# A change to a kernel

A Trainium2 kernel in Tile. Each change is traced through the code before it is run; then its result is given, and at the end why.

## The inputs

From the reference program:

~~~python
kernel_name = 'mk_seq_preln_d4_jaxref_r8_f404c4'
~~~

The reference program's inputs, by name, type and shape:

~~~text
L0_attn_x: float32 [8, 512, 128]
L0_attn_Wq: float32 [128, 128]
L0_attn_gq: float32 [128]
L0_attn_bq: float32 [128]
L0_attn_Wk: float32 [128, 128]
L0_attn_gk: float32 [128]
L0_attn_bk: float32 [128]
L0_attn_Wv: float32 [128, 128]
L0_attn_gv: float32 [128]
L0_attn_bv: float32 [128]
L0_attn_Wp: float32 [128, 128]
L0_attn_bp: float32 [128]
L0_ffn_Wm: float32 [128, 128]
L0_ffn_bm: float32 [128]
L0_ffn_expert_emb: float32 [16, 16]
L0_ffn_W1: float32 [16, 16, 64]
L0_ffn_b1: float32 [16, 64]
L0_ffn_W2: float32 [16, 64, 16]
L0_ffn_b2: float32 [16, 16]
L0_ffn_Wo: float32 [128, 128]
L0_ffn_bo: float32 [128]
L1_attn_w_qkv: float32 [384, 128]
L1_attn_w_out: float32 [128, 128]
L1_ffn_index_b: int32 [256]
L1_ffn_index_t: int32 [256]
L1_ffn_sw1: float32 [64, 128]
L1_ffn_sb1: float32 [64]
L1_ffn_sw2: float32 [64, 128]
L1_ffn_sb2: float32 [64]
L1_ffn_sw3: float32 [128, 64]
L1_ffn_sb3: float32 [128]
L1_ffn_s_ln_g: float32 [64]
L1_ffn_s_ln_b: float32 [64]
L1_ffn_sg_w: float32 [1, 128]
L1_ffn_sg_b: float32 [1]
L1_ffn_eg_w: float32 [8, 128]
L1_ffn_eg_b: float32 [8]
L1_ffn_exp_bias: float32 [8]
L1_ffn_ew1: float32 [8, 64, 128]
L1_ffn_eb1: float32 [8, 64]
L1_ffn_ew2: float32 [8, 64, 128]
L1_ffn_eb2: float32 [8, 64]
L1_ffn_ew3: float32 [8, 128, 64]
L1_ffn_eb3: float32 [8, 128]
L1_ffn_sel_ln_g: float32 [64]
L1_ffn_sel_ln_b: float32 [64]
L2_attn_q_w: float32 [16, 64, 128]
L2_attn_q_b: float32 [16, 1, 64]
L2_attn_k_w: float32 [16, 64, 128]
L2_attn_k_b: float32 [16, 1, 64]
L2_attn_v_w: float32 [16, 64, 128]
L2_attn_v_b: float32 [16, 1, 64]
L2_attn_l_w: float32 [128, 1024]
L2_attn_l_b: float32 [1, 128]
L2_ffn_expert_weights: float32 [1024, 2]
L2_ffn_expert_indices: int32 [1024, 2]
L2_ffn_w1_A: float32 [512, 128]
L2_ffn_w1_B: float32 [512, 512]
L2_ffn_w2_A: float32 [512, 512]
L2_ffn_w2_B: float32 [512, 128]
L3_attn_W1: float32 [128, 128]
L3_attn_W2: float32 [128, 128]
L3_attn_bias: float32 [128]
L3_attn_embeddings_table: float32 [21, 128]
L3_ffn_w_gate: float32 [352, 128]
L3_ffn_w_up: float32 [352, 128]
L3_ffn_w_down: float32 [128, 352]
~~~

## The kernel

This version passes the check below. Parts that the changes do not touch are left out, as marked.

~~~python
from contextlib import ExitStack, contextmanager
import numpy as np
import concourse.bacc as bacc
import concourse.bass as bass
import concourse.tile as tile
from concourse import mybir
from concourse.bass_utils import run_bass_kernel_spmd
F32 = mybir.dt.float32
I32 = mybir.dt.int32
U32 = mybir.dt.uint32
AF = mybir.ActivationFunctionType
ALU = mybir.AluOpType
AX = mybir.AxisListType
P = 128
D = 128
NB = 8
TB = 512
J = TB // P
NT = NB * J
EPS = 1e-5
def _constants():
    p = np.arange(P)
# ... lines 23 to 50 stand in the diff
        "wv": w["L0_attn_Wv"].T,
        "wp": w["L0_attn_Wp"].T,
        "gamma": np.stack([w["L0_attn_gq"], w["L0_attn_gk"], w["L0_attn_gv"]], 1),
        "beta": np.stack([w["L0_attn_bq"], w["L0_attn_bk"], w["L0_attn_bv"]], 1),
    }
    blobs["f0"] = {
        "wm": w["L0_ffn_Wm"],
        "bm": w["L0_ffn_bm"][:, None],
        "emb": np.tile(w["L0_ffn_expert_emb"], (8, 1)),
        "w1": np.tile(w["L0_ffn_W1"].transpose(1, 0, 2).reshape(16, 1024), (8, 1)),
        "b1": np.tile(w["L0_ffn_b1"].T, (2, 1)),
        "w2": np.tile(w["L0_ffn_W2"].transpose(1, 0, 2).reshape(64, 256), (2, 1)),
        "b2": np.tile(w["L0_ffn_b2"], (8, 1)),
        "wo": w["L0_ffn_Wo"],
    }
    pad = np.zeros((64, D), np.float32)
# ... lines 67 to 79 left out
    blobs["a2"] = {
        "q": w["L2_attn_q_w"].reshape(1024, D).T,
        "k": w["L2_attn_k_w"].reshape(1024, D).T,
        "v": w["L2_attn_v_w"].reshape(1024, D).T,
        "qb": w["L2_attn_q_b"].reshape(8, P).T,
        "kb": w["L2_attn_k_b"].reshape(8, P).T,
        "l": _rows(w["L2_attn_l_w"].T),
    }
    blobs["f2"] = {
        "w1a": w["L2_ffn_w1_A"].T,
# ... lines 90 to 102 stand in the diff
    }
    blobs["rows"] = {
        "sb12": np.concatenate([w["L1_ffn_sb1"], w["L1_ffn_sb2"]])[None, :],
        "gates": np.concatenate([w["L1_ffn_eg_b"], w["L1_ffn_sg_b"]])[None, :],
        "eb1": w["L1_ffn_eb1"].reshape(1, 512),
        "eb2": w["L1_ffn_eb2"].reshape(1, 512),
    }
    blobs["bc"] = {
# ... lines 111 to 122 left out
    for blob, parts in blobs.items():
        at, spans[blob] = 0, {}
# ... lines 125 to 129 left out
def body(ctx, tc, dram, spans, x_in, ib, it, ic, ei, out):
    nc = tc.nc
    const = ctx.enter_context(tc.tile_pool(name="const", bufs=1))
    resid = ctx.enter_context(tc.tile_pool(name="resid", bufs=1))
    stat = ctx.enter_context(tc.tile_pool(name="stat", bufs=3))
    norm = ctx.enter_context(tc.tile_pool(name="norm", bufs=2))
    banks = {}
    @contextmanager
    def psum(tags):
        with tc.tile_pool(name="psum", bufs=1, space=bass.MemoryType.PSUM) as pool:
            banks.update(pool=pool, tags=tags)
            yield
    def bank2():
        return banks["pool"].tile([P, 2, TB], F32, tag="two", name="ps2", bufs=banks["tags"]["two"])
    def bank3():
# ... lines 145 to 177 stand in the diff
    half = const.tile([P, 64], F32, tag="half", name="half")
    nc.vector.memset(half, -0.5)
    turn = [0]
    def evacuate(dst, src):
        turn[0] ^= 1
        if turn[0]:
            nc.scalar.copy(dst, src)
        else:
            nc.vector.tensor_copy(dst, src)
    def rstd_(t, var):
        nc.gpsimd.tensor_scalar(t, var, EPS, None, ALU.add)
        nc.gpsimd.tensor_tensor(t, t, half[:, : t.shape[-1]], ALU.pow)
    def normed(b, bias=None):
        s6 = stat.tile([P, J, 6], F32, tag="s6", name="s6")
        mv = stat.tile([P, J, 2], F32, tag="mv", name="mv")
        rs = stat.tile([P, J], F32, tag="rs", name="rs")
# ... lines 194 to 198 left out
        xn = norm.tile([P, J, D], F32, tag="xn", name="xn")
# ... lines 200 to 208 left out
    def ln_block(b, xt=None, bias=None):
        xn = normed(b, bias)
        ps = bank()
        for j in range(J):
            nc.tensor.transpose(ps[:, j * P : (j + 1) * P], xn[:, j, :], ident)
        if xt is None:
            xt = norm.tile([P, TB], F32, tag="xt", name="xt")
        evacuate(xt, ps)
        return xn, xt
    def mm(out_, lhs, rhs, start=True, stop=True):
        nc.tensor.matmul(out_, lhs, rhs, start=start, stop=stop)
    def by_token(terms, bias, width=D, tiles=J):
        ps = bank()
        pv = ps[:, : tiles * width].rearrange("p (j n) -> p j n", j=tiles)
        n = len(terms)
        for j in range(tiles):
            for i, (lhs, rhs) in enumerate(terms):
                last = bias is None and j == tiles - 1 and i == n - 1
                mm(pv[:, j, :], lhs(j), rhs, start=(j == 0 and i == 0), stop=last)
        if bias is not None:
            mm(pv, ones, bias.unsqueeze(1).to_broadcast([1, tiles, width]), start=False, stop=True)
        return pv
    def add_to_residual(b, pv):
        nc.vector.tensor_tensor(x[b], x[b], pv, ALU.add)
    def cols(t, j):
        return t[:, j * P : (j + 1) * P]
    def l0_attn():
        with tc.tile_pool(name="a0", bufs=2) as wp, tc.tile_pool(name="a0h", bufs=1) as hp:
# ... lines 237 to 249 left out
            sc = hp.tile([P, 3], F32, tag="sc", name="sc")
# ... lines 251 to 285 left out
    def l0_ffn():
        with ExitStack() as st:
            once = st.enter_context(tc.tile_pool(name="f0c", bufs=1))
            gp = tc.tile_pool(name="f0g", bufs=2)
            w1 = once.tile([P, 16, 2, 64], F32, tag="w1", name="w1")
            w2 = once.tile([P, 16, 2, 16], F32, tag="w2", name="w2")
# ... lines 292 to 316 left out
            acc = once.tile([P, NB, TB], F32, tag="acc", name="acc")
# ... lines 318 to 322 left out
            def route(b, wp):
# ... lines 324 to 359 left out
                two = bank2()
                for j in range(J):
                    nc.tensor.transpose(cols(two[:, 0, :], j), both_f[:, j, :], ident)
                g = wp.tile([P, TB], F32, tag="g", name="g")
                evacuate(g, two[:, 0, :])
                nc.sync.dma_start(gates[b], g)
                mm(two[:, 1, :], b2_f, g)
                evacuate(acc[:, b, :], two[:, 1, :])
            with psum({"two": 3, "one": 2}), gp as wp:
                for b in range(NB):
                    route(b, wp)
# ... lines 371 to 382 stand in the diff
                hm = wp.tile([P, 4, TB], F32, tag="hm", name="hm", bufs=3)
                p1, p3 = bank("first"), bank3()
                for i in (1, 2, 3, 0):
                    r = slice(32 * i, 32 * (i + 1))
                    mm(
                        p3[:, i - 1, :] if i else p1,
                        w1[r, e, :, :].rearrange("p a i -> p (a i)"),
                        h[r, b, :],
                    )
                bias = f0["b1"][:, e : e + 1]
# ... lines 393 to 395 left out
            def second_half(b, e, hm, gs):
                po = bank()
                for i in range(4):
                    mm(
                        po[32 * i : 32 * (i + 1), :],
                        w2[:, e, :, :].rearrange("p a o -> p (a o)"),
                        hm[:, i, :],
                    )
                pr = wp.tile([P, TB], F32, tag="pr", name="pr")
                nc.vector.tensor_tensor(pr, po, gs, ALU.mult)
                nc.gpsimd.tensor_tensor(acc[:, b, :], acc[:, b, :], pr, ALU.add)
            def finish(b):
                terms = [(lambda j: acc[:, b, j * P : (j + 1) * P], f0["wo"])]
                add_to_residual(b, by_token(terms, None))
            units = [(b, e) for b in range(NB) for e in range(16)]
# ... lines 411 to 419 stand in the diff
                    if n < len(units):
                        hms[n] = first_half(*units[n])
                    if n < 2:
# ... lines 423 to 431 stand in the diff
    def l1_attn():
        with tc.tile_pool(name="a1", bufs=2) as wp:
            def feature_map(dst, src, shape):
                ex = wp.tile(shape, F32, tag=f"ex{len(shape)}", name="ex")
                re = wp.tile(shape, F32, tag=f"re{len(shape)}", name="re")
                nc.scalar.activation(ex, src, AF.Exp)
                nc.scalar.activation(re, src, AF.Relu)
                nc.vector.scalar_tensor_tensor(dst, ex, 1.0, re, ALU.min, ALU.add)
            for b in range(NB):
                _, xt = ln_block(b)
# ... lines 442 to 474 left out
    def l1_ffn():
        with ExitStack() as st:
# ... lines 477 to 495 left out
            def gated(dst, xt, tiles):
                pv = by_token([(lambda j: cols(xt, j), l1["sw12"])], rows["sb12"], tiles=tiles)
                s = wp.tile([P, J, 64], F32, tag="silu", name="silu")
                nc.scalar.activation(s[:, :tiles, :], pv[:, :, :64], AF.Silu)
                nc.vector.tensor_tensor(dst, s[:, :tiles, :], pv[:, :, 64:], ALU.mult)
# ... lines 501 to 516 left out
            one = once.tile([P, 2, 8], F32, tag="one", name="one")
# ... lines 518 to 537 left out
                at = wp.tile([P, 8], U32, tag="at", name="at")
# ... lines 539 to 631 left out
            for b in range(NB):
# ... lines 633 to 643 left out
                pc = by_token([(lambda j, m=m: cols(put[:, m, :], j), val[:, m, :]) for m in range(2)], None)
                for j in range(J):
                    t = b * J + j
                    for src, by in ((pv, rest), (pc, inv)):
                        nc.vector.scalar_tensor_tensor(
                            x[b][:, j, :],
                            src[:, j, :],
                            by[:, t : t + 1],
                            x[b][:, j, :],
# ... lines 653 to 674 stand in the diff
                    pq, pk = bank(), bank()
                    mm(pq, cols(a2["q"], cc), xts[b])
                    mm(pk, cols(a2["k"], cc), xts[b])
                    q = wp.tile([P, TB], F32, tag="q", name="q", bufs=3)
                    k = wp.tile([P, TB], F32, tag="k", name="k", bufs=3)
                    nc.scalar.activation(q, pq, AF.Identity, bias=qb[:, cc : cc + 1], scale=0.125)
# ... lines 681 to 718 stand in the diff
            def context(n):
                ex, sm, vs = exs.pop(n)
                ps = bank("c")
                for kt in range(J):
                    for i in range(2):
# ... lines 724 to 730 stand in the diff
                ct = wp.tile([P, TB], F32, tag="ct", name="ct")
                nc.scalar.copy(ct, ps)
                return ct
            def output(n, ct):
                b, cc = divmod(n, 8)
                if cc == 0:
                    outs[b] = bank("o")
                for j in range(J):
                    mm(
                        cols(outs[b], j),
                        cols(ct, j),
                        cols(a2["l"], cc),
                        start=(cc == 0 and j == 0),
                        stop=(cc == 7 and j == J - 1),
# ... lines 745 to 967 stand in the diff
    arrays["x"] = np.ascontiguousarray(w["L0_attn_x"].reshape(NT * P, D))
    arrays["ib"] = np.ascontiguousarray(w["L1_ffn_index_b"].reshape(1, 256))
    arrays["it"] = np.ascontiguousarray(w["L1_ffn_index_t"].reshape(1, 256))
    by_row = np.stack([w["L1_ffn_index_b"], w["L1_ffn_index_t"]]).reshape(2, 2, P)
    arrays["ic"] = np.ascontiguousarray(by_row.transpose(2, 0, 1))
    arrays["ei"] = np.ascontiguousarray(
        w["L2_ffn_expert_indices"].reshape(8, P, 2).transpose(1, 0, 2)
    )
# ... lines 976 to 988 left out
~~~

## The check

Each version is built for the chip and then run in the instruction-level simulator with its race detector on. The run must end, and the outputs must be finite and agree with the reference within bounds. A version can fail by a data race, a semaphore race, a deadlock, NaN or inf, wrong values, a read of memory that it has not written, or a refusal by the build. The simulator fills memory that was never written with NaN and refuses most reads of bytes that still belong to an earlier tile. Tile gives a tile its slot at its first write; tiles of one tag take their slots in the order in which the code first writes them, while other ready work may be reordered; a deadlock over slots is found when the kernel is built. The race detector takes semaphore waits and drains, with what follows from them, as order. Queue order serves between TensorE's matmuls and transposes, except in the row-tile case below; on another engine it does not order a compute instruction's write after an earlier compute instruction's read, whatever the distance. It also counts as data races, when nothing orders them, two engines on one PSUM bank and 32-partition quadrant, reads included; two matmuls from different row tiles of one tiling mode into one bank and quadrant; and two Pool instructions in which different Q7 cores both read or both write the same 16 partitions, the cores being counted from each operand's start partition. A wait on an engine's compute instruction covers its earlier compute instructions. Most reads of SBUF or PSUM bytes last written under another tensor's name are refused, padding included.

## Change 1, to the kernel above

~~~diff
--- before.py
+++ after.py
@@ -23,28 +23,25 @@
     ident = np.eye(P)
     mask8 = p[:, None] // 8 == p[None, :] // 8
     mask16 = p[:, None] // 16 == p[None, :] // 16
-    expand = np.zeros((P, 4, P))
-    for e in range(8):
-        expand[e, e // 2, (e % 2) * 64 : (e % 2 + 1) * 64] = 1.0
     parts = {
         "ident": ident,
         "mask8": mask8,
         "mask16": mask16,
-        "eq16": p[:, None] % 16 == np.arange(16)[None, :],
         "half16": (p[:, None] // 16) % 2 == np.arange(2)[None, :],
         "half64": p[:, None] // 64 == np.arange(2)[None, :],
         "rank16": np.broadcast_to(16.0 - np.arange(16), (P, 16)),
         "iota512": np.broadcast_to(np.arange(512), (P, 512)),
         "iota8": np.broadcast_to(np.arange(8), (P, 8)),
         "token": np.arange(NT)[None, :] * P + p[:, None],
-        "expand": expand.reshape(P, 4 * P),
     }
     return {k: np.asarray(v, np.float32) for k, v in parts.items()}
 def _rows(a, chunk=P):
     k = a.shape[0] // chunk
     return a.reshape(k, chunk, a.shape[1]).transpose(1, 0, 2).reshape(chunk, k * a.shape[1])
 def _layout(w):
-    blobs = {"c": _constants()}
+    parts = _constants()
+    late = ("ident", "iota8")
+    blobs = {"c": {k: parts.pop(k) for k in late}, "ce": parts}
     blobs["a0"] = {
         "wq": w["L0_attn_Wq"].T,
         "wk": w["L0_attn_Wk"].T,
@@ -90,13 +87,15 @@
         "w1b": _rows(w["L2_ffn_w1_B"]),
         "w2a": _rows(w["L2_ffn_w2_A"].T),
         "w2b": _rows(w["L2_ffn_w2_B"]),
-        "ew": w["L2_ffn_expert_weights"].reshape(8, P, 2).transpose(1, 0, 2).reshape(P, 16),
     }
     pad3 = np.zeros((32, D), np.float32)
     blobs["l3"] = {
         "w1": w["L3_attn_W1"],
         "w2": w["L3_attn_W2"],
         "taps": w["L3_attn_embeddings_table"].T,
+    }
+    blobs["l3w"] = {
+        "ew": w["L2_ffn_expert_weights"].reshape(8, P, 2).transpose(1, 0, 2).reshape(P, 16),
         "gate": _rows(np.concatenate([w["L3_ffn_w_gate"], pad3], 0)),
         "up": _rows(np.concatenate([w["L3_ffn_w_up"], pad3], 0)),
         "down": w["L3_ffn_w_down"],
@@ -145,33 +144,37 @@
         return banks["pool"].tile([P, 3, TB], F32, tag="three", name="ps3", bufs=banks["tags"]["three"])
     def bank(tag="one"):
         return banks["pool"].tile([P, TB], F32, tag=tag, name="ps1", bufs=banks["tags"][tag])
-    def load(blob, engine):
+    early = ExitStack()
+    first = early.enter_context(tc.tile_pool(name="first", bufs=1))
+    def load(blob, engine, pool=const):
         rows, cols = dram[blob].shape
-        t = const.tile([rows, cols], F32, tag=f"blob_{blob}", name=f"blob_{blob}")
+        t = pool.tile([rows, cols], F32, tag=f"blob_{blob}", name=f"blob_{blob}")
         engine.dma_start(t, dram[blob])
         return {k: t[:, lo:hi] for k, (lo, hi) in spans[blob].items()}
     x = [resid.tile([P, J, D], F32, tag=f"x{b}", name=f"x{b}") for b in range(NB)]
     c = load("c", nc.scalar)
+    c.update(load("ce", nc.scalar, first))
     for b in range(NB):
         nc.sync.dma_start(x[b], x_in[b * TB : (b + 1) * TB, :].rearrange("(j p) d -> p j d", p=P))
-    a0 = load("a0", nc.scalar)
-    rows = load("rows", nc.scalar)
+    a0 = load("a0", nc.scalar, first)
+    rows = load("rows", nc.scalar, first)
     n_bc = dram["bc"].shape[1]
     bc_t = const.tile([P, n_bc], F32, tag="blob_bc", name="blob_bc")
     nc.sync.dma_start(bc_t, dram["bc"].partition_broadcast(P))
     bc = {k: bc_t[:, lo:hi] for k, (lo, hi) in spans["bc"].items()}
-    f0 = load("f0", nc.scalar)
-    l1 = load("l1", nc.sync)
-    idx_bc = const.tile([P, 2, 256], I32, tag="idx_bc", name="idx_bc")
-    idx_col = const.tile([P, 2, 2], I32, tag="idx_col", name="idx_col")
+    f0 = load("f0", nc.scalar, first)
+    l1 = load("l1", nc.sync, first)
+    idx_bc = first.tile([P, 2, 256], I32, tag="idx_bc", name="idx_bc")
+    idx_col = first.tile([P, 2, 2], I32, tag="idx_col", name="idx_col")
     for k, src in enumerate((ib, it)):
         nc.sync.dma_start(idx_bc[:, k, :], src.partition_broadcast(P))
     nc.sync.dma_start(idx_col, ic)
-    exp_i = const.tile([P, 8, 2], I32, tag="exp_i", name="exp_i")
+    exp_i = first.tile([P, 8, 2], I32, tag="exp_i", name="exp_i")
     nc.sync.dma_start(exp_i, ei)
+    l3 = load("l3", nc.sync)
+    l3w = load("l3w", nc.sync, first)
+    f2 = load("f2", nc.sync)
     a2 = load("a2", nc.sync)
-    f2 = load("f2", nc.sync)
-    l3 = load("l3", nc.sync)
     ident = c["ident"]
     ones = const.tile([1, P], F32, tag="ones", name="ones")
     nc.vector.memset(ones, 1.0)
@@ -371,12 +374,12 @@
             st.enter_context(psum({"three": 2, "first": 1, "one": 1}))
             wp = st.enter_context(tc.tile_pool(name="f0", bufs=2))
             def spread(b, k):
-                gs = wp.tile([P, 4, TB], F32, tag="gs", name="gs", bufs=4)
-                src = gates[b].rearrange("(h k e) t -> k h e t", h=8, k=4)[k]
+                gs = wp.tile([P, 2, TB], F32, tag="gs", name="gs", bufs=6)
+                src = gates[b].rearrange("(h k e) t -> k h e t", h=8, k=8)[k]
                 for hd in range(8):
                     nc.sync.dma_start(
                         gs[16 * hd : 16 * (hd + 1), :, :],
-                        src[hd].unsqueeze(0).to_broadcast([16, 4, TB]),
+                        src[hd].unsqueeze(0).to_broadcast([16, 2, TB]),
                     )
                 return gs
             def first_half(b, e):
@@ -411,9 +414,9 @@
             with tc.manual_schedule():
                 gs = {}
                 def fetch(n):
-                    if n < 4 * NB:
-                        gs[n] = spread(n // 4, n % 4)
-                for n in range(3):
+                    if n < 8 * NB:
+                        gs[n] = spread(n // 8, n % 8)
+                for n in range(5):
                     fetch(n)
                 hms = {}
                 for n in range(len(units) + 2):
@@ -423,9 +426,9 @@
                         continue
                     k = n - 2
                     b, e = units[k]
-                    if k % 4 == 0:
-                        fetch(k // 4 + 3)
-                    second_half(b, e, hms.pop(k), gs[k // 4][:, e % 4, :])
+                    if k % 2 == 0:
+                        fetch(k // 2 + 5)
+                    second_half(b, e, hms.pop(k), gs[k // 2][:, e % 2, :])
                     if e == 2 and b > 0:
                         finish(b - 1)
                 finish(NB - 1)
@@ -653,22 +656,145 @@
                             ALU.mult,
                             ALU.add,
                         )
-    def l2_attn():
-        with tc.tile_pool(name="a2", bufs=2) as wp:
+    I3 = 352
+    chunks = [(0, P), (1, P), (2, I3 - 2 * P)]
+    def fp4_scale(pool, src, blocks):
+        shape = [P, blocks, 16]
+        s3 = src.rearrange("p (n k) -> p n k", k=16)
+        sc = pool.tile([P, blocks], F32, tag=f"fsc{blocks}", name="fsc")
+        rc = pool.tile([P, blocks], F32, tag=f"frc{blocks}", name="frc")
+        a = pool.tile(shape, F32, tag=f"fa{blocks}", name="fa")
+        nc.vector.tensor_reduce(sc, s3, AX.X, ALU.max, apply_absolute_value=True)
+        nc.vector.tensor_scalar(sc, sc, 1.0 / 6.0, 1e-12, ALU.mult, ALU.max)
+        nc.vector.tensor_scalar(rc, sc, 1.0 + 2.0**-22, None, ALU.mult)
+        nc.vector.reciprocal(rc, rc)
+        nc.vector.tensor_tensor(a, s3, rc.unsqueeze(2).to_broadcast(shape), ALU.mult)
+        return sc, a
+    def fp4_round(pool, dst, sc, a, blocks):
+        shape = [P, blocks, 16]
+        m = pool.tile(shape, F32, tag=f"fm{blocks}", name="fm")
+        nc.vector.tensor_scalar(
+            m.bitcast(I32), a.bitcast(I32), 0x7F800000, None, ALU.bitwise_and
+        )
+        nc.vector.tensor_scalar(m, m, 1.0, 1.5 * 2.0**22, ALU.max, ALU.mult)
+        nc.vector.tensor_tensor(a, a, m, ALU.add)
+        nc.vector.tensor_tensor(a, a, m, ALU.subtract)
+        nc.gpsimd.tensor_tensor(
+            dst.rearrange("p (n k) -> p n k", k=16),
+            a,
+            sc.unsqueeze(2).to_broadcast(shape),
+            ALU.mult,
+        )
+    def late_weights():
+        wt = {}
+        with tc.tile_pool(name="lw", bufs=1) as wp:
+            for name in ("gate", "up"):
+                wq = wp.tile([P, 3 * D], F32, tag="wq", name="wq_" + name)
+                fp4_round(wp, wq, *fp4_scale(wp, l3w[name], 24), 24)
+                ps = bank()
+                for i, n in chunks:
+                    nc.tensor.transpose(ps[:, i * P : i * P + n], cols(wq, i)[:n], ident[:n, :n])
+                wt[name] = const.tile([P, I3], F32, tag="wt_" + name, name="wt_" + name)
+                evacuate(wt[name], ps[:, :I3])
+            wq = wp.tile([P, I3], F32, tag="wq", name="wq_down")
+            fp4_round(wp, wq, *fp4_scale(wp, l3w["down"], 22), 22)
+            ps = bank()
+            for i, n in chunks:
+                nc.tensor.transpose(ps[:n, i * P : (i + 1) * P], wq[:, i * P : i * P + n], ident)
+            wt["down"] = const.tile([P, 3, P], F32, tag="wd", name="wd")
+            evacuate(wt["down"][:, :2, :], ps[:, : 2 * P].rearrange("p (i n) -> p i n", i=2))
+            evacuate(wt["down"][:96, 2, :], ps[:96, 2 * P : 3 * P])
+            ef = wp.tile([P, 8, 2], F32, tag="ef", name="ef")
+            nc.vector.tensor_copy(ef, exp_i)
+            ew = l3w["ew"].rearrange("p (t k) -> p t k", t=8)
+            gk = wp.tile([P, 2, 8, 8], F32, tag="gk", name="gk")
+            for t in range(8):
+                for k in range(2):
+                    nc.vector.tensor_scalar(
+                        gk[:, k, t, :],
+                        c["iota8"],
+                        ef[:, t, k : k + 1],
+                        ew[:, t, k : k + 1],
+                        ALU.is_equal,
+                        ALU.mult,
+                    )
+            gate = wp.tile([P, 8, 8], F32, tag="gate", name="gate")
+            nc.vector.tensor_tensor(gate, gk[:, 0, :, :], gk[:, 1, :, :], ALU.add)
+            gates2 = tc.dram_tile([8, 2, TB], F32, name="gates2")
+            for b in range(2):
+                pg = bank()
+                for j in range(J):
+                    nc.tensor.transpose(pg[:8, j * P : (j + 1) * P], gate[:, b * J + j, :], ident)
+                gt = wp.tile([8, TB], F32, tag="gt", name="gt", bufs=2)
+                evacuate(gt, pg[:8, :])
+                nc.sync.dma_start(gates2[:, b, :], gt)
+        return wt, gates2
+    def late(wt, gates2):
+        with tc.tile_pool(name="a2", bufs=2) as wp, tc.tile_pool(name="l3", bufs=1) as lp:
+            N = NB * 8
             qb = wp.tile([P, 8], F32, tag="qb", name="qb", bufs=1)
-            nc.vector.tensor_scalar(qb, a2["qb"], 0.125, None, ALU.mult)
             xts, vs_, qks, exs, outs = {}, {}, {}, {}, {}
-            N = NB * 8
-            def norm_(b):
-                if b < NB:
-                    _, xts[b] = ln_block(b, bias="lb")
-                    vs_[b] = wp.tile([P, J, 1024], F32, tag="v", name="v")
-            def values(b, u):
-                if b < NB:
-                    j, s = u // 2, slice(u % 2 * TB, (u % 2 + 1) * TB)
+            steps = {}
+            def at(frame, hook, *fs):
+                steps.setdefault((frame, hook), []).extend(fs)
+            def hook(frame, kind):
+                for f in steps.pop((frame, kind), ()):
+                    f()
+            def norm_steps(b, dst, bias=None):
+                t = {}
+                def stats():
+                    s6 = stat.tile([P, J, 6], F32, tag="s6", name="s6")
+                    t["mv"] = mv = stat.tile([P, J, 2], F32, tag="mv", name="mv")
+                    t["rs"] = rs = stat.tile([P, J], F32, tag="rs", name="rs")
+                    for j in range(J):
+                        nc.vector.bn_stats(s6[:, j, :], x[b][:, j, :])
+                    for j in range(J):
+                        nc.vector.bn_aggr(mv[:, j, :], s6[:, j, :])
+                    rstd_(rs, mv[:, :, 1])
+                def scale():
+                    mv, rs = t["mv"], t["rs"]
+                    nb = stat.tile([P, J], F32, tag="nb", name="nb")
+                    t["xn"] = xn = norm.tile([P, J, D], F32, tag="xn", name="xn")
+                    nc.vector.scalar_tensor_tensor(nb, mv[:, :, 0], -1.0, rs, ALU.mult, ALU.mult)
+                    for j in range(J):
+                        nc.scalar.activation(
+                            xn[:, j, :],
+                            x[b][:, j, :],
+                            AF.Identity,
+                            bias=nb[:, j : j + 1],
+                            scale=rs[:, j : j + 1],
+                        )
+                    if bias is not None:
+                        nc.gpsimd.tensor_tensor(
+                            x[b], x[b], bc[bias].unsqueeze(1).to_broadcast([P, J, D]), ALU.add
+                        )
+                def turn_():
                     ps = bank()
-                    mm(ps, cols(xts[b], j), a2["v"][:, s])
-                    nc.vector.tensor_tensor(vs_[b][:, j, s], ps, bc["vb"][:, s], ALU.add)
+                    for j in range(J):
+                        nc.tensor.transpose(cols(ps, j), t["xn"][:, j, :], ident)
+                    nc.scalar.copy(dst(), ps)
+                return stats, scale, turn_, t
+            def new_xt(b):
+                def make():
+                    xts[b] = wp.tile([P, TB], F32, tag="xt", name="xt")
+                    return xts[b]
+                return make
+            def values(n):
+                if n < N:
+                    b, cc = divmod(n, 8)
+                    ps = bank()
+                    pv = ps.rearrange("p (j n) -> p j n", j=J)
+                    for j in range(J):
+                        mm(
+                            pv[:, j, :],
+                            cols(xts[b], j),
+                            cols(a2["v"], cc),
+                            start=(j == 0),
+                            stop=(j == J - 1),
+                        )
+                    vs_[n] = v = wp.tile([P, J, P], F32, tag="v", name="v")
+                    bias = cols(bc["vb"], cc).unsqueeze(1).to_broadcast([P, J, P])
+                    nc.vector.tensor_tensor(v, pv, bias, ALU.add)
             def queries(n):
                 if n < N:
                     b, cc = divmod(n, 8)
@@ -681,38 +807,36 @@
                     nc.vector.tensor_scalar(k, pk, a2["kb"][:, cc : cc + 1], None, ALU.add)
                     qks[n] = q, k
             def scores(n, half):
-                b, cc = divmod(n, 8)
                 q, k = qks[n]
                 if half == 0:
-                    ex = wp.tile([P, 2, J, TB], F32, tag="ex", name="ex")
+                    ex = {}
                     sm = wp.tile([P, J, 2], F32, tag="sm", name="sm")
                     vs = wp.tile([P, J, 2, 64], F32, tag="vs", name="vs")
                     exs[n] = ex, sm, vs
                 ex, sm, vs = exs[n]
-                tiles = slice(2 * half, 2 * half + 2)
                 for kt in (2 * half, 2 * half + 1):
                     ps = bank2()
                     for i in range(2):
                         r = slice(64 * i, 64 * (i + 1))
                         mm(ps[:, i, :], k[r, kt * P : (kt + 1) * P], q[r, :])
+                    ex[kt] = wp.tile([P, 2, TB], F32, tag="ex", name="ex", bufs=7)
                     nm = wp.tile([P, 2], F32, tag="nm", name="nm", bufs=4)
                     nc.vector.tensor_reduce(nm, ps, AX.X, ALU.max, negate=True)
                     for i in range(2):
                         nc.scalar.activation(
-                            ex[:, i, kt, :],
+                            ex[kt][:, i, :],
                             ps[:, i, :],
                             AF.Exp,
                             bias=nm[:, i : i + 1],
                             accum_out=sm[:, kt, i : i + 1],
                         )
             def weigh(n, half):
-                b, cc = divmod(n, 8)
                 ex, sm, vs = exs[n]
                 tiles = slice(2 * half, 2 * half + 2)
                 nc.vector.reciprocal(sm[:, tiles, :], sm[:, tiles, :])
                 nc.gpsimd.tensor_tensor(
                     vs[:, tiles, :, :],
-                    vs_[b][:, tiles, cc * P : (cc + 1) * P].rearrange("p j (i n) -> p j i n", i=2),
+                    vs_[n][:, tiles, :].rearrange("p j (i n) -> p j i n", i=2),
                     sm[:, tiles, :].unsqueeze(3).to_broadcast([P, 2, 2, 64]),
                     ALU.mult,
                 )
@@ -724,7 +848,7 @@
                         mm(
                             ps[64 * i : 64 * (i + 1), :],
                             vs[:, kt, i, :],
-                            ex[:, i, kt, :],
+                            ex[kt][:, i, :],
                             start=(kt == 0),
                             stop=(kt == J - 1),
                         )
@@ -745,223 +869,267 @@
                     )
                 if cc == 7:
                     add_to_residual(b, outs[b].rearrange("p (j d) -> p j d", j=J))
-            with tc.manual_schedule():
-                norm_(0)
-                queries(0)
-                queries(1)
-                for u in range(8):
-                    values(0, u)
-                norm_(1)
-                for n in range(N + 1):
-                    b, cc = divmod(n, 8)
-                    if n < N:
-                        scores(n, 0)
-                    ct = context(n - 1) if n > 0 else None
-                    if n < N:
-                        weigh(n, 0)
-                        scores(n, 1)
-                    queries(n + 2)
-                    if n > 0:
-                        output(n - 1, ct)
-                    if n < N:
-                        values(b + 1, cc)
-                        weigh(n, 1)
-                    if cc == 7:
-                        norm_(b + 2)
-    def l2_ffn():
-        with ExitStack() as st:
-            once = st.enter_context(tc.tile_pool(name="f2c", bufs=1))
-            wp = st.enter_context(tc.tile_pool(name="f2", bufs=2))
-            ef = once.tile([P, 8, 2], F32, tag="ef", name="ef")
-            nc.vector.tensor_copy(ef, exp_i)
-            ew = f2["ew"].rearrange("p (t k) -> p t k", t=8)
-            gk = once.tile([P, 2, 8, 8], F32, tag="gk", name="gk")
-            for t in range(8):
-                for k in range(2):
-                    nc.vector.tensor_scalar(
-                        gk[:, k, t, :],
-                        c["iota8"],
-                        ef[:, t, k : k + 1],
-                        ew[:, t, k : k + 1],
-                        ALU.is_equal,
-                        ALU.mult,
-                    )
-            gate = once.tile([P, 8, 8], F32, tag="gate", name="gate")
-            nc.vector.tensor_tensor(gate, gk[:, 0, :, :], gk[:, 1, :, :], ALU.add)
             w1b = f2["w1b"].rearrange("p (c f) -> p c f", c=4)
             w2a = f2["w2a"].rearrange("p (f e) -> p f e", f=4)
-            for b in range(2):
-                pg = bank()
-                for j in range(J):
-                    nc.tensor.transpose(pg[:8, j * P : (j + 1) * P], gate[:, b * J + j, :], ident)
-                gt = wp.tile([8, TB], F32, tag="gt", name="gt")
-                evacuate(gt, pg[:8, :])
-                _, xt = ln_block(b)
-                cg = wp.tile([P, 4, TB], F32, tag="cg", name="cg")
-                for cc in range(4):
+            ges = {}
+            def fetch(b):
+                ges[b] = lp.tile([P, 4, TB], F32, tag="ge", name="ge")
+                for i in range(2):
+                    nc.sync.dma_start(
+                        ges[b][64 * i : 64 * (i + 1), :, :],
+                        gates2.rearrange("(c i) b t -> i b c t", i=2)[i, b]
+                        .unsqueeze(0)
+                        .to_broadcast([64, 4, TB]),
+                    )
+            def experts(b, xt):
+                cg = lp.tile([P, 4, TB], F32, tag="cg", name="cg")
+                hms, pcs = {}, {}
+                def low(cc):
                     pa = bank()
                     mm(pa, cols(f2["w1a"], cc), xt)
-                    a = wp.tile([P, TB], F32, tag="a", name="a")
-                    evacuate(a, pa)
-                    hm = wp.tile([P, 4, 2, TB], F32, tag="hm", name="hm")
-                    for f in range(4):
+                    a = lp.tile([P, TB], F32, tag="lowa", name="lowa", bufs=2)
+                    nc.vector.tensor_copy(a, pa)
+                    return a
+                def up(cc, a, fs):
+                    for f in fs:
+                        hms[cc, f] = wp.tile([P, 2, TB], F32, tag="ex", name="hm", bufs=7)
                         p1 = bank2()
                         for i in range(2):
                             r = slice(64 * i, 64 * (i + 1))
                             mm(p1[:, i, :], w1b[r, cc, f * P : (f + 1) * P], a[r, :])
-                        nc.scalar.activation(hm[:, f, :, :], p1, AF.Gelu)
-                    pc = bank()
-                    for f in range(4):
+                        nc.scalar.activation(hms[cc, f], p1, AF.Gelu)
+                def down(cc, fs):
+                    if fs[0] == 0:
+                        pcs[cc] = bank("c")
+                    for f in fs:
                         for i in range(2):
                             e = 2 * cc + i
                             mm(
-                                pc[64 * i : 64 * (i + 1), :],
+                                pcs[cc][64 * i : 64 * (i + 1), :],
                                 w2a[:, f, e * 64 : (e + 1) * 64],
-                                hm[:, f, i, :],
+                                hms[cc, f][:, i, :],
                                 start=(f == 0),
                                 stop=(f == 3),
                             )
-                    pe = bank()
-                    mm(pe, cols(c["expand"], cc)[:8], gt)
-                    ge = wp.tile([P, TB], F32, tag="ge", name="ge")
-                    evacuate(ge, pe)
-                    nc.vector.tensor_tensor(cg[:, cc, :], pc, ge, ALU.mult)
-                terms = [(lambda j, i=i: cols(cg[:, i, :], j), cols(f2["w2b"], i)) for i in range(4)]
-                add_to_residual(b, by_token(terms, None))
-    def l3_attn():
-        with tc.tile_pool(name="a3", bufs=2) as wp:
-            pad = 20
-            for b in range(NB):
-                xp = wp.tile([P, pad + TB], F32, tag="xp", name="xp")
-                nc.gpsimd.memset(xp[:, :pad], 0.0)
-                ln_block(b, xp[:, pad:], "b3")
-                acc = wp.tile([P, TB], F32, tag="acc", name="acc")
-                nc.vector.tensor_scalar(
-                    acc, xp[:, pad - 1 : pad - 1 + TB], l3["taps"][:, 1:2], None, ALU.mult
-                )
-                for i in range(2, pad + 1):
-                    nc.vector.scalar_tensor_tensor(
-                        acc,
-                        xp[:, pad - i : pad - i + TB],
-                        l3["taps"][:, i : i + 1],
-                        acc,
-                        ALU.mult,
-                        ALU.add,
-                    )
-                terms = [
-                    (lambda j, xp=xp: xp[:, pad + j * P : pad + (j + 1) * P], l3["w1"]),
-                    (lambda j, acc=acc: cols(acc, j), l3["w2"]),
-                ]
-                add_to_residual(b, by_token(terms, None))
-    def fp4(pool, dst, src, blocks):
-        shape = [P, blocks, 16]
-        s3 = src.rearrange("p (n k) -> p n k", k=16)
-        magic = 1.5 * 2.0**22
-        def whole(tag):
-            return pool.tile(shape, F32, tag=f"{tag}{blocks}", name=tag)
-        sc = pool.tile([P, blocks], F32, tag=f"fsc{blocks}", name="fsc")
-        rc = pool.tile([P, blocks], F32, tag=f"frc{blocks}", name="frc")
-        a, m = whole("fa"), whole("fm")
-        nc.vector.tensor_reduce(sc, s3, AX.X, ALU.max, apply_absolute_value=True)
-        nc.vector.tensor_scalar(sc, sc, 1.0 / 6.0, 1e-12, ALU.mult, ALU.max)
-        nc.vector.tensor_scalar(rc, sc, 1.0 + 2.0**-22, None, ALU.mult)
-        nc.vector.reciprocal(rc, rc)
-        nc.vector.tensor_tensor(a, s3, rc.unsqueeze(2).to_broadcast(shape), ALU.mult)
-        nc.vector.tensor_scalar(
-            m.bitcast(I32), a.bitcast(I32), 0x7F800000, None, ALU.bitwise_and
-        )
-        nc.vector.tensor_scalar(m, m, 1.0, magic, ALU.max, ALU.mult)
-        nc.vector.tensor_tensor(a, a, m, ALU.add)
-        nc.vector.tensor_tensor(a, a, m, ALU.subtract)
-        nc.gpsimd.tensor_tensor(
-            dst.rearrange("p (n k) -> p n k", k=16),
-            a,
-            sc.unsqueeze(2).to_broadcast(shape),
-            ALU.mult,
-        )
-    def l3_ffn():
-        with ExitStack() as st:
-            once = st.enter_context(tc.tile_pool(name="f3c", bufs=1))
-            wp = st.enter_context(tc.tile_pool(name="f3", bufs=1))
-            w3 = st.enter_context(tc.tile_pool(name="f3b", bufs=2))
-            I = 352
-            chunks = [(0, P), (1, P), (2, I - 2 * P)]
-            wt = {}
-            for name in ("gate", "up"):
-                wq = once.tile([P, 3 * D], F32, tag="wq_" + name, name="wq_" + name)
-                fp4(wp, wq, l3[name], 24)
-                ps = bank()
-                for i, n in chunks:
-                    nc.tensor.transpose(ps[:, i * P : i * P + n], cols(wq, i)[:n], ident[:n, :n])
-                wt[name] = once.tile([P, I], F32, tag="wt_" + name, name="wt_" + name)
-                evacuate(wt[name], ps[:, :I])
-            wq = once.tile([P, I], F32, tag="wq_down", name="wq_down")
-            fp4(wp, wq, l3["down"], 22)
-            ps = bank()
-            for i, n in chunks:
-                nc.tensor.transpose(ps[:n, i * P : (i + 1) * P], wq[:, i * P : i * P + n], ident)
-            wd = once.tile([P, 3, P], F32, tag="wd", name="wd")
-            evacuate(wd[:, :2, :], ps[:, : 2 * P].rearrange("p (i n) -> p i n", i=2))
-            evacuate(wd[:96, 2, :], ps[:96, 2 * P : 3 * P])
-            for b in range(NB):
-                xn = normed(b)
-                xq = w3.tile([P, TB], F32, tag="xq", name="xq")
-                fp4(w3, xq, xn.rearrange("p j d -> p (j d)"), 32)
+                    if fs[-1] == 3:
+                        nc.vector.tensor_tensor(cg[:, cc, :], pcs[cc], ges[b][:, cc, :], ALU.mult)
+                a = low(0)
+                for cc in range(5):
+                    nxt = low(cc + 1) if cc < 3 else None
+                    for fs in ((0, 1), (2, 3)):
+                        if cc < 4:
+                            up(cc, a, fs)
+                        if cc > 0:
+                            down(cc - 1, fs)
+                    a = nxt
                 ps = bank()
                 for j in range(J):
-                    nc.tensor.transpose(cols(ps, j), cols(xq, j), ident)
-                xt = norm.tile([P, TB], F32, tag="xt", name="xt")
-                evacuate(xt, ps)
-                h = w3.tile([P, J, I], F32, tag="h", name="h")
-                for j in range(J):
-                    pg = bank2()
-                    mm(pg[:, 0, :I], cols(xt, j), wt["gate"])
-                    mm(pg[:, 1, :I], cols(xt, j), wt["up"])
-                    s = w3.tile([P, I], F32, tag="s", name="s")
-                    nc.scalar.activation(s, pg[:, 0, :I], AF.Silu)
-                    nc.vector.tensor_tensor(h[:, j, :], s, pg[:, 1, :I], ALU.mult)
-                hq = w3.tile([P, J, I], F32, tag="hq", name="hq")
-                for i in range(0, J, 2):
-                    fp4(
-                        w3,
-                        hq[:, i : i + 2, :].rearrange("p j i -> p (j i)"),
-                        h[:, i : i + 2, :].rearrange("p j i -> p (j i)"),
-                        44,
+                    for i in range(4):
+                        mm(
+                            cols(ps, j),
+                            cols(cg[:, i, :], j),
+                            cols(f2["w2b"], i),
+                            start=(j == 0 and i == 0),
+                            stop=(j == J - 1 and i == 3),
+                        )
+                add_to_residual(b, ps.rearrange("p (j d) -> p j d", j=J))
+                if b == 0:
+                    fetch(1)
+            pad = 20
+            def layer3(b, f0_):
+                t = {}
+                def new_xp():
+                    t["xp"] = xp = lp.tile([P, pad + TB], F32, tag="xp", name="xp", bufs=2)
+                    nc.gpsimd.memset(xp[:, :pad], 0.0)
+                    return xp[:, pad:]
+                def tap(i):
+                    return t["xp"][:, pad - i : pad - i + TB], l3["taps"][:, i : i + 1]
+                def conv_v(*taps):
+                    for i in taps:
+                        src, w = tap(i)
+                        if i == 1:
+                            t["acc"] = lp.tile([P, TB], F32, tag="acc", name="acc", bufs=2)
+                            nc.vector.tensor_scalar(t["acc"], src, w, None, ALU.mult)
+                        else:
+                            nc.vector.scalar_tensor_tensor(
+                                t["acc"], src, w, t["acc"], ALU.mult, ALU.add
+                            )
+                def conv_s(*taps):
+                    for i in taps:
+                        src, w = tap(i)
+                        new = "acs" not in t
+                        tag = "acs" if new else "prod"
+                        p = lp.tile([P, TB], F32, tag=tag, name=tag, bufs=2 if new else 3)
+                        nc.scalar.activation(p, src, AF.Copy, scale=w)
+                        if new:
+                            t["acs"] = p
+                        else:
+                            nc.gpsimd.tensor_tensor(t["acs"], t["acs"], p, ALU.add)
+                def join():
+                    nc.vector.tensor_tensor(t["acc"], t["acc"], t["acs"], ALU.add)
+                def conv_out():
+                    ps = bank()
+                    for j in range(J):
+                        for i, (lhs, w) in enumerate(
+                            ((t["xp"][:, pad:], l3["w1"]), (t["acc"], l3["w2"]))
+                        ):
+                            mm(
+                                cols(ps, j),
+                                cols(lhs, j),
+                                w,
+                                start=(j == 0 and i == 0),
+                                stop=(j == J - 1 and i == 1),
+                            )
+                    add_to_residual(b, ps.rearrange("p (j d) -> p j d", j=J))
+                def quant_x1():
+                    src = t2["xn"].rearrange("p j d -> p (j d)")
+                    t["fx"] = fp4_scale(lp, src, 32)
+                def quant_x2():
+                    t["xq"] = t["fx"][1].rearrange("p n k -> p (n k)")
+                    fp4_round(lp, t["xq"], *t["fx"], 32)
+                def turn_x():
+                    ps = bank()
+                    for j in range(J):
+                        nc.tensor.transpose(cols(ps, j), cols(t["xq"], j), ident)
+                    t["xt"] = lp.tile([P, TB], F32, tag="xt3", name="xt3", bufs=2)
+                    nc.scalar.copy(t["xt"], ps)
+                def gated(j):
+                    if j == 0:
+                        t["h"] = lp.tile([P, J, I3], F32, tag="h", name="h")
+                    pg, pu = bank(), bank()
+                    mm(pg[:, :I3], cols(t["xt"], j), wt["gate"])
+                    mm(pu[:, :I3], cols(t["xt"], j), wt["up"])
+                    s = lp.tile([P, I3], F32, tag="s", name="s", bufs=2)
+                    nc.scalar.activation(s, pg[:, :I3], AF.Tanh, scale=0.5)
+                    nc.vector.scalar_tensor_tensor(s, s, 1.0, pg[:, :I3], ALU.add, ALU.mult)
+                    nc.vector.scalar_tensor_tensor(
+                        t["h"][:, j, :], s, 0.5, pu[:, :I3], ALU.mult, ALU.mult
                     )
-                po = bank()
-                ht = w3.tile([P, J, 3, P], F32, tag="ht", name="ht")
-                for j in range(J):
-                    pt = bank()
-                    for i, n in chunks:
-                        nc.tensor.transpose(
-                            pt[:n, i * P : (i + 1) * P], hq[:, j, i * P : i * P + n], ident
+                def part(name, i):
+                    return t[name][:, 2 * i : 2 * i + 2, :].rearrange("p j i -> p (j i)")
+                def quant_h1(i):
+                    t["fh", i] = fp4_scale(lp, part("h", i), 44)
+                def quant_h2(i):
+                    fp4_round(lp, part("h", i), *t["fh", i], 44)
+                def turn_h(i):
+                    if i == 0:
+                        t["ht"] = lp.tile([P, J, 3, P], F32, tag="ht", name="ht")
+                    for j in (2 * i, 2 * i + 1):
+                        pt = bank()
+                        for k, n in chunks:
+                            nc.tensor.transpose(
+                                pt[:n, k * P : (k + 1) * P], t["h"][:, j, k * P : k * P + n], ident
+                            )
+                        nc.scalar.copy(
+                            t["ht"][:, j, :2, :], pt[:, : 2 * P].rearrange("p (i n) -> p i n", i=2)
                         )
-                    evacuate(ht[:, j, :2, :], pt[:, : 2 * P].rearrange("p (i n) -> p i n", i=2))
-                    evacuate(ht[:96, j, 2, :], pt[:96, 2 * P : 3 * P])
-                for j in range(J):
-                    for i, n in chunks:
-                        mm(
-                            cols(po, j),
-                            ht[:n, j, i, :],
-                            wd[:n, i, :],
-                            start=(j == 0 and i == 0),
-                            stop=(j == J - 1 and i == 2),
-                        )
-                add_to_residual(b, po.rearrange("p (j d) -> p j d", j=J))
+                        nc.scalar.copy(t["ht"][:96, j, 2, :], pt[:96, 2 * P : 3 * P])
+                def down():
+                    po = bank()
+                    for j in range(J):
+                        for k, n in chunks:
+                            mm(
+                                cols(po, j),
+                                t["ht"][:n, j, k, :],
+                                wt["down"][:n, k, :],
+                                start=(j == 0 and k == 0),
+                                stop=(j == J - 1 and k == 2),
+                            )
+                    add_to_residual(b, po.rearrange("p (j d) -> p j d", j=J))
+                    nc.sync.dma_start(
+                        out[b * TB : (b + 1) * TB, :].rearrange("(j p) d -> p j d", p=P), x[b]
+                    )
+                stats, scale, turn_, _ = norm_steps(b, new_xp, "b3")
+                stats2, scale2, _, t2 = norm_steps(b, None)
+                plan = [
+                    (0, "E", stats),
+                    (1, "Y", scale),
+                    (1, "E", turn_),
+                    (2, "Y", lambda: (conv_s(11, 12, 13), conv_v(1, 2, 3))),
+                    (2, "E", lambda: (conv_s(14, 15), conv_v(4, 5, 6))),
+                    (3, "Y", lambda: (conv_s(16, 17, 18), conv_v(7, 8))),
+                    (3, "E", lambda: (conv_s(19, 20), conv_v(9, 10))),
+                    (4, "Y", join),
+                    (4, "E", conv_out),
+                    (5, "Y", stats2),
+                    (5, "E", scale2),
+                    (6, "Y", quant_x1),
+                    (7, "Y", quant_x2),
+                    (7, "E", turn_x),
+                    (8, "Y", lambda: gated(0)),
+                    (9, "Y", lambda: gated(1)),
+                    (10, "Y", lambda: gated(2)),
+                    (11, "Y", lambda: gated(3)),
+                    (11, "E", lambda: quant_h1(0)),
+                    (12, "E", lambda: quant_h2(0)),
+                    (13, "E", lambda: quant_h1(1)),
+                    (14, "Y", lambda: turn_h(0)),
+                    (14, "E", lambda: quant_h2(1)),
+                    (15, "Y", lambda: turn_h(1)),
+                    (15, "E", down),
+                ]
+                for frame, kind, f in plan:
+                    at(f0_ + frame, kind, f)
+            for b in range(2, NB):
+                stats, scale, turn_, _ = norm_steps(b, new_xt(b), "lb")
+                at(8 * b - 13, "E", stats)
+                at(8 * b - 12, "Y", scale)
+                at(8 * b - 10, "E", turn_)
+            start = [8 * b + (10 if b < 2 else 8) for b in range(NB)]
+            experts_after = {}
+            for b in range(2):
+                made = {}
+                def make(made=made):
+                    made["xt"] = lp.tile([P, TB], F32, tag="xt3", name="xt3", bufs=2)
+                    return made["xt"]
+                stats, scale, turn_, _ = norm_steps(b, make)
+                at(8 * b + 8, "E", stats)
+                at(8 * b + 9, "Y", scale)
+                at(8 * b + 9, "E", turn_)
+                experts_after[8 * b + 9] = (b, made)
+            for b in range(NB):
+                layer3(b, start[b])
+            with tc.manual_schedule():
+                nc.vector.tensor_scalar(qb, a2["qb"], 0.125, None, ALU.mult)
+                fetch(0)
+                for f in norm_steps(0, new_xt(0), "lb")[:3]:
+                    f()
+                queries(0)
+                queries(1)
+                values(0)
+                for f in norm_steps(1, new_xt(1), "lb")[:3]:
+                    f()
+                for n in range(start[-1] + 16):
+                    b, cc = divmod(n, 8)
+                    if n < N:
+                        scores(n, 0)
+                    ct = context(n - 1) if 0 < n <= N else None
+                    if n < N:
+                        weigh(n, 0)
+                    hook(n, "Y")
+                    if n < N:
+                        scores(n, 1)
+                    queries(n + 2)
+                    if ct is not None:
+                        output(n - 1, ct)
+                    values(n + 1)
+                    if n < N:
+                        weigh(n, 1)
+                    hook(n, "E")
+                    if n in experts_after:
+                        eb, made = experts_after[n]
+                        experts(eb, made["xt"])
+            assert not steps, steps
     with psum({"two": 2, "one": 4}):
         l0_attn()
+        late_args = late_weights()
     l0_ffn()
     with psum({"two": 2, "one": 4}):
         for step in (l1_attn, l1_ffn):
             step()
+    early.close()
     with psum({"two": 2, "c": 1, "o": 1, "one": 2}):
-        l2_attn()
-    with psum({"two": 2, "one": 4}):
-        for step in (l2_ffn, l3_attn, l3_ffn):
-            step()
-    for b in range(NB):
-        engine = nc.sync if b % 2 else nc.scalar
-        engine.dma_start(out[b * TB : (b + 1) * TB, :].rearrange("(j p) d -> p j d", p=P), x[b])
+        late(*late_args)
 def build(inputs):
     w = {k: np.asarray(v) for k, v in inputs.items()}
     arrays, spans = _joined(_layout(w))
~~~

### Trace

1. Hunks in order.
 - Constants: `eq16` and `expand` go; "c" keeps `ident` and `iota8`, the rest moves to "ce".
 - Blobs: `ew`, `gate`, `up` and `down` move to "l3w".
 - Loads: a new pool `first` holds "ce", a0, rows, f0, l1, l3w, `idx_bc`, `idx_col` and `exp_i`.
 - l0_ffn: `gs` is [P, 2, TB] with bufs=6, keyed by pairs of experts.
 - fp4 is split into `fp4_scale` and `fp4_round`; `late_weights` runs after l0_attn.
 - `late` replaces l2_attn, l2_ffn, l3_attn and l3_ffn: `ex` becomes per-kt tiles with bufs=7, `hm` shares that tag, and a table of frames places the layer-3 work in the attention loop.
 - The output DMA moves into `down`; `early.close()` stands before the last psum block.

2. Constants. `expand` was read by the removed `cols(c["expand"], cc)[:8]`. No printed remaining line reads `eq16`; readers in the left-out lines cannot be settled here. `c.update(...)` restores the other names.

3. Does anything in `late` read a tile of `first` after the close? Besides `x`, `gates2`, `half` and the tiles it makes itself, it reads a2, f2, l3, bc, `ident` and `wt`. Of these a2, f2 and l3 use the default `pool=const`, bc_t is a const tile, `ident` is in "c", and the `wt` tiles come from `const.tile`. `l3w` and `exp_i` are read only in `late_weights`, before the close. This closes.

4. l0_ffn gates. `fetch(0..4)` fills 5 of 6 slots. At k=0, `fetch(5)` takes the sixth. At k=2, `fetch(6)` takes the slot of gs[0], whose last reader was second_half of k=1, already written. At k=126, fetch(68) is cut by `n < 64`. Head hd and pair k select rows 16*hd + 2k + {0,1}, and `e % 2` picks the second index, so expert 2k+e agrees. No fault.

5. `late_weights`. Tag `wq` has one slot; each version is fully transposed before the next is written. `gates2[:, b, :]` receives 8 rows e. In `fetch`, `"(c i) b t -> i b c t"` gives row 2c+i to partitions 64i and up, which matches `e = 2 * cc + i`. `wt["down"]` rows 96 and up of chunk 2 are not written, and `[:n, k, :]` with n=96 does not read them.

6. Tag `ex`, attention alone. Iteration n: `scores(n, 0)` writes 2 tiles while the 4 tiles of n-1 are live, 6 in all. `context(n - 1)` reads those 4, then `scores(n, 1)` writes 2. The peak of 6 fits in 7.

7. Tag `ex` with the experts. `experts_after[8 * b + 9]` gives n=9 and n=17, and `experts(eb, ...)` stands at the end of the iteration. At the end of n=9, ex[9] has kt 0..3 written, and their only reader is `context(9)`, called as `context(n - 1)` at n=10. So 4 of 7 slots are held.

8. Running `experts(0)`: `low(0)`, `low(1)`, then cc=0.
 - fs=(0,1): `up` writes hm(0,0) and hm(0,1), making 6. `cc > 0` is false, so there is no `down`.
 - fs=(2,3): hm(0,2) makes 7. hm(0,3) is the eighth tile.
 
 The first `down(0, (0, 1))` comes at cc=1, after `up(1, a, (0, 1))`. So at the first write of hm(0,3), the Gelu activation, nothing in the tag has had its last reader written: ex[9] waits for context(9), and hm(0,0..2) for `down(0)`.

9. Could other order rescue it? The block is under `tc.manual_schedule()`, whose written order is taken as each engine's order. On TensorE, after the matmuls of up(0,3) come those of up(1,0) and up(1,1). `bank2()` has `"two": 2`: up(1,1) takes the bank that held up(0,3), so it waits for Gelu(0,3). That activation waits for a slot released only by TensorE matmuls standing later: `down(0, ...)` or `context(9)`. The ring is Gelu(0,3) → slot → down or context → up(1,1) on the queue → Gelu(0,3). It closes on every timing, since under `tc.manual_schedule()` TensorE takes its matmuls in the written order. If slots rotate strictly, the wanted slot is ex[9]'s, which is no better.

10. Is ex[9] perhaps released earlier? `exs.pop(n)` occurs only in `context`, and `weigh(9, ·)` touches `sm`, `vs` and `vs_`, not `ex`. So the four tiles stay live. The finding stands.

11. Tag `h`, pool "l3" with bufs=1. `start` is 10, 18, then 24, 32, ... from `10 if b < 2 else 8`. Blocks 1 and 2 are only 6 frames apart. Block 2's `gated(0)` is at frame 24+8=32 "Y" and makes a new `h`. Block 1's `quant_h2(1)` is at 18+14=32 "E" and `turn_h(1)` at 33 "Y", both using the old `h`. One slot is wanted while later-written instructions still read it: a second slot cycle of the same kind. Blocks 2 and 3 are 8 apart: turn_h(1) at 39, gated(0) at 40, which is in order.

12. Other rotations. `v` bufs=2: values(n+1) takes the slot of v(n-1), finished by weigh(n-1, 1). `xt3` bufs=2: experts at 9 and 17, turn_x at 17, 25, 31, ...; at frame 17 the expert block's xt is written after turn_x of block 0 in the hook list or before it, and only two are live. `ge` bufs=1: `fetch(1)` is after the last read of ges[0]. `prod` bufs=3 is consumed at once by the Pool add.

13. Operands. `nc.scalar.activation(p, src, AF.Copy, scale=w)` takes a [P,1] scale pointer in SBUF; the ScalarE page allows scale as a per-partition pointer. The Pool adds read SBUF only. `scalar_tensor_tensor(s, s, 1.0, pg...)` has one PSUM tensor input. The SiLU identity 0.5·g·(1+tanh(g/2)) holds. SBUF totals cannot be formed, since many tiles stand in left-out lines.

14. PSUM. "c" has one bank: context(8) ends with `nc.scalar.copy(ct, ps)` before pcs[0]. pcs[1] first writes after the multiply of pcs[0] in written order. "o" is untouched by the experts.

15. Weighing. The shortage of `ex` slots at hm(0,3) after frame 9 is met first and holds on every schedule that keeps the written order; the single `h` slot at frame 32 repeats the fault later. Both are slot cycles, which the build reports as a deadlock. A refusal for space or an operand is possible but not shown by the printed lines. The forecast is a deadlock.

Verdict before the run: it deadlocks (chance of passing: 4 in 100).

### Result

The version deadlocked.

~~~text
DeadlockException: Deadlock detected!
Tile ge_6878 (needed by I-6879, InstDMACopy from kernel.py::878) is waiting for a slot of tag 'ge' (without tag= or offset=, a tile's tag is its name) of pool 'l3' (bufs=1); all of that tag's slots are held by ge_5918.
Tile hm_6747 (needed by I-6751, InstActivation from kernel.py::900) is waiting for a slot of tag 'ex' of pool 'a2' (bufs=7); all of that tag's slots are held by ex_6645, ex_6653, ex_6681, ex_6689, hm_6732, hm_6737, hm_6742.
Tile ps2_6762 (needed by I-6763, InstMatmult from kernel.py::222) is waiting for a slot of tag 'two' of pool 'psum' (bufs=2); all of that tag's slots are held by ps2_6748, ps2_6757.
If the tiles on a line above must be live at the same time, raise bufs= for their tag or give some of them another tag.
  line 1154, in kernel: nc, arrays = build(inputs)
  line 1150, in build: with tile.TileContext(nc) as tc, ExitStack() as ctx:
~~~

## Trying a fix

Steps 7 and 8: the seven `ex` holders are four `ex` tiles and `hm_6732`, `hm_6737`, `hm_6742`; `hm_6747` is hm(0,3). `down` must follow `up` within three tiles; more slots would cost space. Step 11's `h` cycle is mended by starting block 2 at 25.

~~~diff
--- before.py
+++ after.py
@@ -917,9 +917,10 @@
                 for cc in range(5):
                     nxt = low(cc + 1) if cc < 3 else None
-                    for fs in ((0, 1), (2, 3)):
+                    for f in range(4):
+                        k = 4 * cc + f - 2
                         if cc < 4:
-                            up(cc, a, fs)
-                        if cc > 0:
-                            down(cc - 1, fs)
+                            up(cc, a, (f,))
+                        if 0 <= k < 16:
+                            down(k // 4, (k % 4,))
                     a = nxt
                 ps = bank()
@@ -1076,5 +1077,5 @@
                 at(8 * b - 12, "Y", scale)
                 at(8 * b - 10, "E", turn_)
-            start = [8 * b + (10 if b < 2 else 8) for b in range(NB)]
+            start = [8 * b + (10 if b < 2 else 9 if b == 2 else 8) for b in range(NB)]
             experts_after = {}
             for b in range(2):
~~~

At most three `hm` tiles stand beside four `ex` tiles, so 7 slots suffice and each Gelu waits only for an earlier-written `down`. At frames 33 and 40 the old block's `turn_h(1)` precedes the next `gated(0)`, so one `h` slot serves. No space is added. Left-out lines, or a race or wrong value that the deadlock hid, remain the risk; the printed rotations otherwise come out in order. Chance of passing: 82 in 100.

The patched version passed the check.

The pass confirms that the two edits cure the deadlock for the check; the patched version was not run on a chip. "`down` must follow `up` within three tiles" is too strong: more slots, or `context(9)` ahead of `experts`, would do too. "Only for an earlier-written `down`" is also too strong: each Gelu waits for its matmuls too, and the first three of each `experts` call need no `down`, since three slots of the tag stand free of unread tiles after the earlier `context` calls. Block 2 starts one frame later; the `start` edit was not tested alone.

## Why change 1 failed

Tiles of one tag share its `bufs` slots, and a slot comes free after the last access to its tile, here its last reader; the message names the tiles that hold the slots. Under `tc.manual_schedule()` an engine cannot reach a reader that stands behind an instruction which itself waits, directly or through another engine, for that slot. Here the Gelu of hm(0,3) waits for an `ex` slot, the matmul of up(1,1) waits for the bank that this Gelu must read, and the matmuls that would free a slot stand behind it on TensorE. The `ge` line follows from this: `fetch(1)` waits for the multiplies in `experts(0)` that read `ges[0]`. Before the change, `hm` had its own tag in l2_ffn's pool, apart from the attention loop, and `h` had two slots.

On a chip. The build stops while the instructions are being ordered, so no program exists and nothing reaches a chip.

The trace in hindsight. Steps 7 to 9 decided it, and the message bears out their count and the wait on `two`.

Step 11's second ring recounts from the code, but the build stopped earlier, so that ring alone was not run. In the patched version it is gone: with `start` 25, block 2's `gated(0)` moves to 33 "Y", listed after block 1's `turn_h(1)`, and block 3's stands at 40 "Y", after block 2's.

Steps 2 and 13 left `eq16`'s unseen readers and the SBUF total open. The patch touches neither and passes, which settles both for the check.

To carry over. When a new stage borrows a tag inside a software-pipelined loop, count the slots still held by tiles whose reader comes in the next iteration, then add the stage's own tiles up to its first release, and recount after each release. Where the sum exceeds `bufs`, see whether the engine of the releasing reader can reach it without waiting on the instruction that lacks the slot; if it cannot, the order deadlocks.
